# A change to a kernel

A Trainium2 kernel in raw Bass. Each change is traced through the code before it is run; then its result is given, and at the end why.

## The inputs

From the reference program:

~~~python
kernel_name = 'mk_conv_preact_d2_conv_nchw192_c01b93'
~~~

The reference program's inputs, by name, type and shape:

~~~text
x: float32 [32, 192, 64, 64]
L0_conv_w_qk: float32 [384, 192, 1, 1]
L0_conv_b_qk: float32 [384]
L0_conv_w_q5: float32 [192, 1, 5, 5]
L0_conv_b_q5: float32 [192]
L0_conv_w_k5: float32 [192, 1, 5, 5]
L0_conv_b_k5: float32 [192]
L0_conv_w_v: float32 [192, 192, 1, 1]
L0_conv_b_v: float32 [192]
L0_conv_w_cape: float32 [192, 1, 5, 5]
L0_conv_b_cape: float32 [192]
L1_conv_z: float32 [1, 32, 55, 55]
L1_conv_W1: float32 [64, 32]
L1_conv_b1: float32 [64]
L1_conv_f1: float32 [1, 64, 1, 1]
L1_conv_W2: float32 [64, 64]
L1_conv_b2: float32 [64]
L1_conv_f2: float32 [1, 64, 1, 1]
L1_conv_W3: float32 [192, 64]
L1_conv_deltas: float32 [1, 192, 1, 1]
L1_conv_shift: float32 [1, 192, 1, 1]
L1_conv_bias: float32 [1, 192, 1, 1]
L1_conv_distance_map: float32 [1, 1, 55, 55]
~~~

## The kernel

This version passes the check below. Parts that the changes do not touch are left out, as marked.

~~~python
from contextlib import ExitStack
import concourse.bass as bass
from concourse import mybir
F32 = mybir.dt.float32
F32R = mybir.dt.float32r
ALU = mybir.AluOpType
ACT = mybir.ActivationFunctionType
AX = mybir.AxisListType
P = 128
IMAGES, CHANNELS, HEIGHT, WIDTH = 32, 192, 64, 64
PW = 2
WP = WIDTH // PW
WH = WP // 2
HALVES = 2 * IMAGES
C8 = 8
CG = CHANNELS // C8
KC = 2
KP = CHANNELS // KC
QKV = 3 * CHANNELS
NORM_GROUPS = 32
PER_NORM = CHANNELS // NORM_GROUPS
NORM_COUNT = PER_NORM * HEIGHT * WIDTH
EPS = 1e-5
HEADS = 4
HD = CHANNELS // HEADS
# ... lines 26 to 42 left out
def view(ap, offset, dims):
    return bass.AP(tensor=ap.tensor, offset=ap.offset + offset, ap=[ap.ap[0], *dims])
def matmul3(pe, out, w_hi, w_lo, x_hi, x_lo, start, stop):
    pe.matmul(out, w_hi, x_hi, start=start, stop=False)
    pe.matmul(out, w_hi, x_lo, start=False, stop=False)
    return pe.matmul(out, w_lo, x_hi, start=False, stop=stop)
def filter_phase(nc, a, kpad):
    inv2pi, magic = 0.15915494309189535, 12582912.0
    c1, c2 = 6.28125, 0.0019353071795864769
# ... lines 52 to 54 left out
    with ExitStack() as ctx:
        sb = lambda n, s, d=F32: ctx.enter_context(nc.sbuf_tensor(n, s, d))
        sem = lambda n: ctx.enter_context(nc.semaphore(n))
# ... lines 58 to 71 left out
        ps = ctx.enter_context(nc.psum_tensor("f_ps", [P, 8, 512], F32))
        loaded, cleared, products, steps, funcs, stored = (
            sem(n) for n in ("f_loaded", "f_cleared", "f_products", "f_steps", "f_funcs", "f_stored"))
        LOADS = 7
        block = ctx.enter_context(nc.Block())
        @block.sync
        def _(sp):
            for dst, src in ((z[:, :], a["z"]), (w1[:, :], a["w1t"]), (w2[:, :], a["w2t"]),
                             (w3[:, :], a["w3t"]), (hid[:, :], a["hid"]), (chan[:, :, :], a["chan"]),
                             (dist[:, :], a["dist"].partition_broadcast(KP))):
                sp.dma_start(dst, src).then_inc(loaded, 16)
            sp.wait_ge(steps, 28)
            for k in range(KC):
                sp.dma_start(kpad[k * KP:(k + 1) * KP, :], padded[:, k, :]).then_inc(stored, 16)
            sp.wait_ge(stored, 16 * KC)
        @block.gpsimd
        def _(pool):
            pool.memset(padded[:, :, :], 0.0).then_inc(cleared, 1)
        @block.tensor
        def _(pe):
# ... lines 92 to 102 left out
            for k in range(KC):
                if k:
                    pe.wait_ge(steps, 20)
# ... lines 106 to 110 left out
        def _(act):
            act.wait_ge(steps, 1)
            for k in range(KC):
                act.activation(decay[:, k, :], dist[:, :], ACT.Exp, scale=slope[:, k:k + 1]).then_inc(funcs, 1)
            act.wait_ge(steps, 7)
            act.activation(h1[:, :], turns[:, :], ACT.Sin).then_inc(funcs, 1)
            act.wait_ge(steps, 13)
            act.activation(h2[:, :], turns[:, :], ACT.Sin).then_inc(funcs, 1)
        @block.vector
        def _(dve):
            done = [0]
            def step(ins):
                done[0] += 1
                ins.then_inc(steps, 1)
                dve.wait_ge(steps, done[0])
            dve.wait_ge(loaded, 16 * LOADS)
            step(dve.scalar_tensor_tensor(slope[:, :], chan[:, 0, :], -1.0, chan[:, 0, :], ALU.mult, ALU.min))
            for layer in range(2):
                dve.wait_ge(products, layer + 1)
                if layer:
                    dve.wait_ge(funcs, 3)
                for i, (r, n) in enumerate(rows):
                    m = dve.tensor_scalar(arg[:, r * K55:(r + n) * K55], ps[0:HID, i, 0:n * K55],
                                          hid[:, 2 * layer:2 * layer + 1], hid[:, 2 * layer + 1:2 * layer + 2],
                                          ALU.add, ALU.mult)
                step(m)
                step(dve.tensor_scalar(turns[:, :], arg[:, :], inv2pi, magic, ALU.mult, ALU.add))
                step(dve.tensor_scalar(turns[:, :], turns[:, :], magic, None, ALU.subtract))
                step(dve.scalar_tensor_tensor(arg[:, :], turns[:, :], -c1, arg[:, :], ALU.mult, ALU.add))
                step(dve.scalar_tensor_tensor(arg[:, :], turns[:, :], -c2, arg[:, :], ALU.mult, ALU.add))
                step(dve.tensor_scalar(turns[:, :], arg[:, :], pi, -pi, ALU.min, ALU.max))
            dve.wait_ge(cleared, 1)
            for k in range(KC):
                dve.wait_ge(products, 3 + k)
                for i, (r, n) in enumerate(rows):
                    dst = view(padded[:, k, :], (HEIGHT - 1 - PAD55 + r) * U55 + MID55 - PAD55, [[U55, n], [1, K55]])
                    step(dve.scalar_tensor_tensor(
                        dst, decay[:, k, r * K55:(r + n) * K55].rearrange("p (a b) -> p a b", b=K55),
                        chan[:, 1, k:k + 1], ps[0:KP, i, 0:n * K55].rearrange("p (a b) -> p a b", b=K55),
                        ALU.add, ALU.mult))
            centre = (HEIGHT - 1) * U55 + MID55
            assert done[0] == 27, done[0]
            for k in range(KC):
# ... lines 154 to 344 stand in the diff
    STEPS = 3 * C8
    SLOTS = 3
    RING = 8
    with ExitStack() as ctx:
        sb = lambda n, s, d=F32: ctx.enter_context(nc.sbuf_tensor(n, s, d))
        sem = lambda n: ctx.enter_context(nc.semaphore(n))
        raw = {n: sb(f"b_raw_{n}", [P, TILE]) for n in ("v0", "v1", "q", "k")}
        t5 = [sb(f"b_t{i}", [P, HEIGHT * U5]) for i in range(RING)]
        th = [sb(f"b_th{i}", [P, U5 * HEIGHT], F32R) for i in range(SLOTS)]
        tl = [sb(f"b_tl{i}", [P, U5 * HEIGHT], F32R) for i in range(SLOTS)]
        xh = [sb(f"b_xh{i}", [P, N], F32R) for i in range(SLOTS)]
        xl = [sb(f"b_xl{i}", [P, N], F32R) for i in range(SLOTS)]
        bias = sb("b_bias", [P, CG * STEPS])
        ps = ctx.enter_context(nc.psum_tensor("b_ps", [P, SLOTS, 2, 512], F32))
        landed = {n: sem(f"b_landed_{n}") for n in raw}
        stored = {n: sem(f"b_stored_{n}") for n in raw}
        t_landed = [sem(f"b_t_landed{i}") for i in range(RING)]
        passed, b_landed, hi, lo, prod, done = (sem("b_" + n) for n in ("passed", "b_landed", "hi", "lo", "prod", "done"))
        block = ctx.enter_context(nc.Block())
        def channel(tile, c):
            return view(raw[tile][:, :], c * WH, [[C8 * WH, 2], [1, WH], [2 * C8 * WH, IMAGES]])
        def in_order(ap):
            return ap.rearrange("p (a w b) -> p a w b", a=2, w=WH)
        def toeplitz_rows(tile):
# ... lines 369 to 374 left out
        def _(sp):
# ... lines 376 to 380 left out
            def load(n, g):
                sp.dma_start(raw[n][:, :], rows(scratch_in[n], g)).then_inc(landed[n], 16)
            def store(n, g, k):
                sp.wait_ge(done, g * (2 * STEPS) + (2 * C8 * (k + 1) + 2 * SLOTS))
                sp.sem_inc(passed, 1)
                sp.dma_start(rows(scratch_out[n], g), raw[n][:, :]).then_inc(stored[n], 16)
            def group(g, i, m, last):
# ... lines 388 to 390 left out
                if not (last and i == 1):
                    sp.wait_ge(stored["q"], m * 32 + (16 * i + 16))
                    sp.sem_inc(passed, 1)
                    load("q", g + 1)
                store("k", g, 2)
                if not last:
                    sp.wait_ge(stored[v], m * 16 + 16)
                    sp.sem_inc(passed, 1)
                    load(v, g + 2)
                if not (last and i == 1):
                    sp.wait_ge(stored["k"], m * 32 + (16 * i + 16))
                    sp.sem_inc(passed, 1)
# ... lines 403 to 412 left out
            for n in raw:
                sp.wait_ge(stored[n], 16 * CG if n in "qk" else 8 * CG)
        @block.gpsimd
        def _(pool):
            def load(n, r):
                row = a["w5"][bass.ds(n, 1), :]
                src = bass.AP(tensor=row.tensor, offset=row.offset, ap=[[1, PW], [U5, HEIGHT], [1, HEIGHT * U5]])
                pool.dma_start(t5[r][:, :], src).then_inc(t_landed[r], 16)
            for r in range(RING):
                load(r, r)
            with pool.Fori(1, CG * STEPS // RING) as m:
                for r in range(RING):
                    pool.wait_ge(lo, m * (2 * RING) + (2 * r + 1 - 2 * RING))
                    pool.sem_inc(passed, 1)
                    load(m * RING + r, r)
        @block.scalar
        def _(act):
            with act.Fori(0, CG // 2) as gg:
                for j in range(2 * STEPS):
                    (tile, c), p, r = place(j), j % SLOTS, j % RING
                    if c == 0:
                        each = 16 if tile[0] == "v" else 32
                        act.wait_ge(landed[tile], gg * each + (16 if tile[0] == "v" else 16 * (j // STEPS + 1)))
                    act.wait_ge(prod, gg * (2 * STEPS) + (j + 1))
                    act.wait_ge(t_landed[r], gg * (16 * 2 * STEPS // RING) + 16 * (j // RING + 1))
                    act.activation(matrices(th[p][:, :]), toeplitz_rows(t5[r]), ACT.Copy).then_inc(hi, 1)
                    act.activation(in_order(xh[p][:, :]), channel(tile, c), ACT.Copy).then_inc(hi, 1)
        @block.vector
        def _(dve):
# ... lines 442 to 453 left out
            def take(gg, j):
                (tile, c), p = place(j), j % SLOTS
                dve.wait_ge(prod, gg * (2 * STEPS) + (j + SLOTS + 1))
                own = bias[:, bass.ds(gg * (2 * STEPS) + j, 1)]
                if tile[0] != "v":
                    dve.wait_ge(done, gg * (4 * STEPS) + (2 * (j // STEPS * STEPS + c + 1) + 2 * SLOTS))
                for h in range(2):
                    at = lambda t: view(raw[t][:, :], (h * C8 + c) * WH, [[1, WH], [2 * C8 * WH, IMAGES]])
                    src = ps[:, p, h, :].rearrange("p (w b) -> p w b", w=WH)
                    if tile[0] == "v":
                        dve.tensor_scalar(at(tile), src, own, None, ALU.add).then_inc(done, 1)
                    else:
                        dve.scalar_tensor_tensor(at(tile), src, own, at(f"v{j // STEPS}"), ALU.add, ALU.add).then_inc(done, 1)
# ... lines 467 to 478 left out
        def _(pe):
            pe.sem_inc(prod, SLOTS)
            with pe.Fori(0, CG * STEPS // SLOTS) as m:
                n = m * SLOTS
                for p in range(SLOTS):
                    pe.wait_ge(lo, n * 2 + 2 * (p + 1))
                    pe.wait_ge(done, n * 2 + 2 * (p + 1))
                    for d in (0, -1, 1):
                        wt = slice((2 * d + 2 * FAR5) * HEIGHT, (2 * d + 2 * FAR5 + 2) * HEIGHT)
                        for h in range(2):
                            w0, w1 = max(d, h * WH), min(WP + d, (h + 1) * WH)
                            o = ps[:, p, h, (w0 - h * WH) * IMAGES:(w1 - h * WH) * IMAGES]
                            src = slice((w0 - d) * IMAGES, (w1 - d) * IMAGES)
                            last = matmul3(pe, o, th[p][:, wt], tl[p][:, wt], xh[p][:, src], xl[p][:, src],
                                           start=d == 0, stop=d == 1)
                    last.then_inc(prod, 1)
def attention_phase(nc, a, qkv, qkc, x1, stats):
    HALF = CG * C8 * WH
    HW = WH // 2
    PARTS = HW - 1
    with ExitStack() as ctx:
        sb = lambda n, s, d=F32: ctx.enter_context(nc.sbuf_tensor(n, s, d))
        sem = lambda n: ctx.enter_context(nc.semaphore(n))
# ... lines 502 to 514 left out
        st = [sb(f"c_st{i}", [P, NORM_GROUPS * 6]) for i in range(2)]
# ... lines 516 to 519 left out
        ps_o = ctx.enter_context(nc.psum_tensor("c_ps_o", [P, 2, 512], F32))
# ... lines 521 to 525 left out
        passed = sem("c_passed")
# ... lines 527 to 531 left out
        block = ctx.enter_context(nc.Block())
# ... lines 533 to 535 left out
        def _(sp):
# ... lines 537 to 546 left out
            def image(i, first):
# ... lines 548 to 570 left out
        def _(pool):
# ... lines 572 to 773 left out
            def statistics(i, h, k):
                if k == 0:
                    dve.wait_ge(x1_made, i * 16 + ((h + 1) * HW + 2))
                    dve.wait_ge(st_stored[h], i * 16 + 16)
                for g in range(k * NORM_GROUPS // PARTS, (k + 1) * NORM_GROUPS // PARTS):
                    m = dve.bn_stats(st[h][:, g * 6:g * 6 + 6], x1t[h][:, g * PER_NORM * WH:(g + 1) * PER_NORM * WH])
                if k == PARTS - 1:
                    m.then_inc(bn_done, 1)
# ... lines 782 to 814 left out
def stats1_phase(nc, a, stats, norm):
    G = NORM_GROUPS
    BG = IMAGES * G
    with ExitStack() as ctx:
        sb = lambda n, s, d=F32: ctx.enter_context(nc.sbuf_tensor(n, s, d))
        sem = lambda n: ctx.enter_context(nc.semaphore(n))
        st = sb("d_st", [P, HALVES * G * 6])
        ones = sb("d_ones", [P, P])
        pairs = sb("d_pairs", [P, HALVES, G])
        sums = sb("d_sums", [P, IMAGES, G])
        mean = sb("d_mean", [P, IMAGES, G])
        dev = sb("d_dev", [P, IMAGES, G])
        var = sb("d_var", [P, IMAGES, G])
        rstd = sb("d_rstd", [P, IMAGES, G])
        rows = sb("d_rows", [1, G, PER_NORM, 2, IMAGES])
        ps = ctx.enter_context(nc.psum_tensor("d_ps", [P, 4, 512], F32))
        loaded, oned, steps, summed, rooted, stored = (
            sem(n) for n in ("d_loaded", "d_oned", "d_steps", "d_summed", "d_rooted", "d_stored"))
        block = ctx.enter_context(nc.Block())
        flat = lambda t: t[:, :, :].rearrange("p b g -> p (b g)")
# ... lines 835 to 837 left out
        def _(sp):
            sp.dma_start(st[:, :], stats.rearrange("p b h n -> p (b h n)")).then_inc(loaded, 16)
            sp.wait_ge(steps, STEP_VAR + 7)
            sp.dma_start(norm.rearrange("(o c) k b -> o (c k b)", o=1),
                         rows[:, :, :, :, :].rearrange("o g c k b -> o (g c k b)")).then_inc(stored, 16)
            sp.wait_ge(stored, 16)
        @block.gpsimd
        def _(pool):
            pool.memset(ones[:, :], 1.0).then_inc(oned, 1)
        @block.tensor
        def _(pe):
            pe.wait_ge(oned, 1)
            for n, (src, after) in enumerate(((sums, 2), (var, STEP_DEV))):
                pe.wait_ge(steps, after)
                for c in range(2):
                    m = pe.matmul(ps[:, 2 * n + c, :], ones[:, :], flat(src)[:, c * 512:(c + 1) * 512],
                                  start=True, stop=True)
                m.then_inc(summed, 1)
        @block.scalar
        def _(act):
            act.wait_ge(steps, STEP_VAR)
            act.activation(flat(dev), flat(var), ACT.Sqrt).then_inc(rooted, 1)
        @block.vector
        def _(dve):
            done = [0]
            def step(ins):
                done[0] += 1
                ins.then_inc(steps, 1)
                dve.wait_ge(steps, done[0])
            def part(o, h):
                return view(st[:, :], h * G * 6 + o, [[2 * G * 6, IMAGES], [6, G]])
# ... lines 869 to 878 left out
            for h in range(2):
                for e in range(2):
                    step(dve.tensor_tensor(dev[:, :, :], part(3 * e + 1, h), mean[:, :, :], ALU.subtract))
                    step(dve.tensor_tensor(dev[:, :, :], dev[:, :, :], dev[:, :, :], ALU.mult))
                    dst = var if n == 0 else dev
# ... lines 884 to 899 left out
def long_phase(nc, a, x1, norm, kpad, out):
    TILE = IMAGES * 2 * C8 * WH
    N = IMAGES * WH
    FAR = (FAR55 - 1) // 2
    TAPS = 2 * FAR + 1
    UNITS = 3
    STEPS = 2 * C8
    NORMS = 5
    with ExitStack() as ctx:
        sb = lambda n, s, d=F32: ctx.enter_context(nc.sbuf_tensor(n, s, d))
        sem = lambda n: ctx.enter_context(nc.semaphore(n))
# ... lines 911 to 918 left out
        xh = [sb(f"e_xh{s}", [P, N], F32R) for s in range(UNITS)]
        xl = [sb(f"e_xl{s}", [P, N], F32R) for s in range(UNITS)]
        res = [sb(f"e_res{i}", [P, 2, N]) for i in range(2)]
        ps = ctx.enter_context(nc.psum_tensor("e_ps", [P, 2, 4, 512], F32))
        landed = [sem(f"e_landed{i}") for i in range(2)]
        t_landed = [sem(f"e_t_landed{i}") for i in range(2)]
        stored = [sem(f"e_stored{i}") for i in range(2)]
        g_made, normed, hi, lo, prod, taken, done, passed = (
            sem("e_" + n) for n in ("g_made", "normed", "hi", "lo", "prod", "taken", "done", "passed"))
        block = ctx.enter_context(nc.Block())
# ... lines 929 to 932 left out
        def matrices(p, s):
            src, first = ((t[p], PW), (g, PW), (g, 2 * PW))[s]
# ... lines 935 to 938 left out
        def _(sp):
            for i in range(2):
                sp.sem_inc(stored[i], 16)
            def load(g, i, first=False):
                if not first:
                    sp.wait_ge(done, g * (2 * C8) + (4 - 4 * C8 + 2 * C8))
                src = x1[bass.ds(g, 1), :, :, :, :].rearrange("o p b h n -> (o p) (b h n)")
                sp.dma_start(raw[i][:, :], src).then_inc(landed[i], 16)
                src = norm[bass.ds(g * C8, C8), :, :].rearrange("c k b -> (c k b)")
                sp.dma_start(nrm[i][:, :, :, :].rearrange("p c k b -> p (c k b)"), src.partition_broadcast(P)).then_inc(landed[i], 16)
            def store(g):
                with sp.Fori(0, C8 // 2) as m:
                    c = m * 2
                    for p in range(2):
                        sp.wait_ge(done, g * (2 * C8) + c * 2 + (2 * p + 6))
                        dst = out[bass.ds(g * C8 + c + p, 1), :, :].rearrange("o p n -> (o p) n")
# ... lines 955 to 968 left out
        def _(pool):
            def load(c, p):
                row = kpad[bass.ds(c, 1), :]
                src = bass.AP(tensor=row.tensor, offset=row.offset, ap=[[1, PW], [U55, HEIGHT], [1, TL55]])
                pool.dma_start(t[p][:, :], src).then_inc(t_landed[p], 16)
# ... lines 974 to 997 left out
        def _(act):
            with act.Fori(0, CG // 2) as gg:
                for j in range(STEPS):
                    p = j % 2
                    for s in range(UNITS):
                        act.wait_ge(prod, gg * (UNITS * STEPS) + (UNITS * j + s + 1))
                        if s == 0:
                            act.wait_ge(t_landed[p], gg * (16 * C8) + 16 * (j // 2 + 1))
                        if s == 1:
                            act.wait_ge(g_made, gg * STEPS + (j + 1))
                        act.activation(taps(th[s][:, :]), matrices(p, s), ACT.Copy).then_inc(hi, 1)
                        if s == 0:
                            act.wait_ge(normed, gg * (NORMS * STEPS) + NORMS * (j + 1))
                        act.activation(xh[s][:, :], (xs, xn[1], xn[0])[s][:, :], ACT.Copy).then_inc(hi, 1)
        @block.vector
        def _(dve):
            dve.sem_inc(done, 4)
            def normalise(gg, j):
                i, c = j // C8, j % C8
                n = gg * (NORMS * STEPS) + NORMS * j
                if c == 0:
                    dve.wait_ge(landed[i], gg * 32 + 32)
                wide = lambda k: view(nrm[i][:, c, k, :], 0, [[0, 2], [0, WH // 2], [1, IMAGES]])
                for e in range(2):
                    dve.tensor_tensor(in_order(xn[e][:, :]), blocks(i, c, e), wide(0), ALU.mult).then_inc(normed, 1)
                for e in range(2):
                    dve.wait_ge(normed, n + (e + 1))
                    dve.tensor_tensor(in_order(xn[e][:, :]), in_order(xn[e][:, :]), wide(1), ALU.subtract).then_inc(normed, 1)
                dve.wait_ge(normed, n + 4)
                dve.tensor_tensor(xs[:, :], xn[0][:, :], xn[1][:, :], ALU.add).then_inc(normed, 1)
                dve.wait_ge(normed, n + 5)
            def lower(gg, j, s):
                n = gg * (2 * UNITS * STEPS) + 2 * (UNITS * j + s)
                dve.wait_ge(hi, n + 1)
                dve.tensor_tensor(taps(tl[s][:, :]), matrices(j % 2, s), taps(th[s][:, :].bitcast(F32)),
                                  ALU.subtract).then_inc(lo, 1)
                dve.wait_ge(hi, n + 2)
                dve.tensor_tensor(xl[s][:, :], (xs, xn[1], xn[0])[s][:, :], xh[s][:, :].bitcast(F32),
                                  ALU.subtract).then_inc(lo, 1)
            def take(gg, j):
                i, c, p = j // C8, j % C8, j % 2
                dve.wait_ge(prod, gg * (UNITS * STEPS) + UNITS * (j + 2))
                dve.wait_ge(stored[p], gg * (16 * C8) + 16 * (j // 2 + 1))
                for e in range(2):
                    dve.tensor_tensor(in_order(res[p][:, e, :]), in_order(ps[:, p, 0, :]), blocks(i, c, e),
                                      ALU.add).then_inc(taken, 1)
                for e, op in enumerate((ALU.subtract, ALU.add)):
                    dve.wait_ge(taken, gg * (2 * STEPS) + (2 * j + e + 1))
                    dve.tensor_tensor(res[p][:, e, :], res[p][:, e, :], ps[:, p, 1 + e, :], op).then_inc(done, 1)
            def groups(gg, first):
                for j in range(STEPS):
# ... lines 1049 to 1051 left out
                    dve.wait_ge(lo, gg * (2 * UNITS * STEPS) + 2 * UNITS * (j + 1))
# ... lines 1053 to 1058 left out
                groups(gg, False)
            take(CG // 2 - 1, STEPS - 1)
        @block.tensor
        def _(pe):
            pe.sem_inc(prod, UNITS)
            order = sorted(range(-FAR, FAR + 1), key=abs)
            with pe.Fori(0, CHANNELS // 2) as m:
                n = m * 2
                for p in range(2):
                    pe.wait_ge(done, n * 2 + 2 * (p + 1))
                    for s in range(UNITS):
                        pe.wait_ge(lo, n * (2 * UNITS) + 2 * (UNITS * p + s + 1))
                        for d in order:
                            wt = slice((d + FAR) * P, (d + FAR + 1) * P)
                            w0, w1 = max(d, 0), WH + min(d, 0)
                            src = slice((w0 - d) * IMAGES, (w1 - d) * IMAGES)
                            m = matmul3(pe, ps[:, p, s, w0 * IMAGES:w1 * IMAGES], th[s][:, wt], tl[s][:, wt],
                                        xh[s][:, src], xl[s][:, src], start=d == 0, stop=d == order[-1])
                        m.then_inc(prod, 1)
def program(nc, a, out, scratch):
    kpad = scratch("kpad", [CHANNELS, LEN55])
    qkv = [scratch(n, [CG, P, IMAGES, 2, C8 * WH]) for n in ("q", "k", "v")]
    qkc = [scratch(n, [CG, P, IMAGES, 2, C8 * WH]) for n in ("q_conv", "k_conv", "cape")]
    x1 = scratch("x1", [CG, P, IMAGES, 2, C8 * WH])
# ... lines 1083 to 1092 stand in the diff
    long_phase(nc, a, x1, norm, kpad, out)
def kernel(**inputs):
    import numpy as np
    import concourse.bacc as bacc
    from concourse.bass_utils import run_bass_kernel_spmd
    f = {k: np.asarray(v) for k, v in inputs.items()}
# ... lines 1099 to 1107 stand in the diff
    for s, name in enumerate(names):
        r0 = HEIGHT - 1 - PAD5
        rows[:, s, :, r0:r0 + K5, 1:1 + K5] = f["L0_conv_w_" + name].reshape(CG, C8, K5, K5)
    chan = np.stack([f["L1_conv_" + n].reshape(KC, KP).T for n in ("deltas", "shift", "bias")], axis=1)
    arrays = {
# ... lines 1113 to 1119 stand in the diff
        "dist": f["L1_conv_distance_map"][0, 0, ::-1, ::-1].reshape(K55 * K55),
        "w1t": f["L1_conv_W1"].T,
        "w2t": f["L1_conv_W2"].T,
# ... lines 1123 to 1129 stand in the diff
    nc = bacc.Bacc("TRN2", target_bir_lowering=False, num_devices=1)
    a = {k: nc.dram_tensor(f"in_{k}", v.shape, F32, kind="ExternalInput").ap() for k, v in arrays.items()}
    out = nc.dram_tensor("out", (CHANNELS, P, WP * IMAGES), F32, kind="ExternalOutput").ap()
    program(nc, a, out, lambda name, shape: nc.dram_tensor(name, shape, F32, kind="Internal").ap())
    r = run_bass_kernel_spmd(nc, [{f"in_{k}": v for k, v in arrays.items()}], core_ids=[0])
    y = r.results[0]["out"].reshape(CHANNELS, PW, HEIGHT, 2, WH, IMAGES)
    return np.ascontiguousarray(y.transpose(5, 0, 2, 4, 3, 1).reshape(IMAGES, CHANNELS, HEIGHT, WIDTH))
~~~

## The check

Each version is built for the chip and then run in the instruction-level simulator with its race detector on. The run must end, and the outputs must be finite and agree with the reference within bounds. A version can fail by a data race, a semaphore race, a deadlock, NaN or inf, wrong values, a read of memory that it has not written, or a refusal by the build. The simulator fills memory that was never written with NaN and refuses most reads of bytes that still belong to an earlier tile.

## Change 1, to the kernel above

~~~diff
--- before.py
+++ after.py
@@ -154,191 +154,248 @@
                 m = dve.tensor_tensor(padded[:, k, centre:centre + 1], padded[:, k, centre:centre + 1],
                                       chan[:, 2, k:k + 1], ALU.add)
             step(m)
-def stats0_phase(nc, a, rstd, shift):
-    TILES = IMAGES * KC
-    FM = 512
-    NS = HEIGHT * WIDTH // FM
-    SUB = 2 * NS
-    with ExitStack() as ctx:
-        sb = lambda n, s, d=F32: ctx.enter_context(nc.sbuf_tensor(n, s, d))
-        sem = lambda n: ctx.enter_context(nc.semaphore(n))
-        xt = sb("s_x", [KP, 4, HEIGHT * WIDTH])
-        st = sb("s_stats", [KP, TILES, NS * 6])
-        mask = sb("s_mask", [KP, KP])
-        mean = sb("s_mean", [KP, TILES])
-        dev = sb("s_dev", [KP, TILES, SUB])
-        var = sb("s_var", [KP, TILES])
-        t = sb("s_t", [KP, TILES])
-        ps = ctx.enter_context(nc.psum_tensor("s_ps", [P, 2, 512], F32))
-        landed = [sem(f"s_landed{i}") for i in range(4)]
-        used, masked, steps, summed, rooted = (sem(n) for n in ("s_used", "s_masked", "s_steps", "s_summed", "s_rooted"))
-        block = ctx.enter_context(nc.Block())
-        @block.sync
-        def _(sp):
-            sp.dma_start(mask[:, :], a["mask"]).then_inc(masked, 16)
-            sp.sem_inc(used, 4)
-            with sp.Fori(0, IMAGES // 2) as m:
-                i = m * 2
-                for j in range(4):
-                    sp.wait_ge(used, i * 2 + (j + 1))
-                    src = a["x_ch"][bass.ds(i + j // 2, 1), (j % 2) * KP:(j % 2 + 1) * KP, :, :]
-                    sp.dma_start(xt[:, j, :], src.rearrange("o c w n -> (o c) (w n)")).then_inc(landed[j], 16)
-        @block.vector
-        def _(dve):
-            with dve.Fori(0, IMAGES // 2) as m:
-                i = m * 2
-                for j in range(4):
-                    dve.wait_ge(landed[j], i * 8 + 16)
-                    for s in range(NS):
-                        m = dve.bn_stats(st[:, bass.ds(i * 2 + j, 1), s * 6:s * 6 + 6], xt[:, j, s * FM:(s + 1) * FM])
-                    m.then_inc(used, 1)
-            dve.wait_ge(used, TILES + 4)
-            done = [0]
-            def step(ins):
-                done[0] += 1
-                ins.then_inc(steps, 1)
-                dve.wait_ge(steps, done[0])
-            flat = st[:, :, :].rearrange("p t s -> p (t s)")
-            part = lambda o: view(flat, o, [[NS * 6, TILES], [3, SUB]])
-            wide = lambda v: view(v, 0, [[1, TILES], [0, SUB]])
-            step(dve.tensor_reduce(t[:, :], part(1), AX.X, ALU.add))
-            dve.wait_ge(summed, 1)
-            step(dve.tensor_scalar(mean[:, :], ps[0:KP, 0, 0:TILES], 1.0 / (PER_NORM * SUB), None, ALU.mult))
-            step(dve.tensor_tensor(dev[:, :, :], part(1), wide(mean[:, :]), ALU.subtract))
-            step(dve.tensor_tensor(dev[:, :, :], dev[:, :, :], dev[:, :, :], ALU.mult))
-            step(dve.scalar_tensor_tensor(dev[:, :, :], dev[:, :, :], FM / 2.0, part(2), ALU.mult, ALU.add))
-            step(dve.tensor_reduce(t[:, :], dev[:, :, :], AX.X, ALU.add))
-            dve.wait_ge(summed, 2)
-            step(dve.tensor_scalar(var[:, :], ps[0:KP, 1, 0:TILES], 1.0 / NORM_COUNT, EPS, ALU.mult, ALU.add))
-            dve.wait_ge(rooted, 1)
-            step(dve.reciprocal(rstd[:, :], t[:, :]))
-            newton(dve, step, rstd[:, :], var[:, :], t[:, :])
-            step(dve.scalar_tensor_tensor(shift[:, :], mean[:, :], -1.0, rstd[:, :], ALU.mult, ALU.mult))
-        @block.tensor
-        def _(pe):
-            pe.wait_ge(masked, 16)
-            for n, after in enumerate((1, 6)):
-                pe.wait_ge(steps, after)
-                pe.matmul(ps[0:KP, n, 0:TILES], mask[:, :], t[:, :], start=True, stop=True).then_inc(summed, 1)
-        @block.scalar
-        def _(act):
-            act.wait_ge(steps, 7)
-            act.activation(t[:, :], var[:, :], ACT.Sqrt).then_inc(rooted, 1)
 def newton(dve, step, y, v, t):
     step(dve.tensor_tensor(t, y, y, ALU.mult))
     step(dve.tensor_tensor(t, t, v, ALU.mult))
     step(dve.tensor_scalar(t, t, -0.5, 1.5, ALU.mult, ALU.add))
     step(dve.tensor_tensor(y, y, t, ALU.mult))
-def project_phase(nc, a, rstd, shift, qkv):
+def project_phase(nc, a, qkv):
     PX = WH * P
     NC = QKV // 2
+    REST = CHANNELS - P
+    BIAS_HI, BIAS_LO = 96, REST
     SLOTS = 4
+    PAIRS = WH // 2
+    FM = 512
+    CHUNKS = PX // FM
+    PARTS = 2 * 2 * CHUNKS
+    STEPS = 16
     with ExitStack() as ctx:
         sb = lambda n, s, d=F32: ctx.enter_context(nc.sbuf_tensor(n, s, d))
         sem = lambda n: ctx.enter_context(nc.semaphore(n))
-        x = [sb(f"a_x{i}", [KP, KC, PX]) for i in range(2)]
-        xh = [sb(f"a_xh{i}", [KP + 1, KC, PX], F32R) for i in range(2)]
-        xl = [sb(f"a_xl{i}", [KP, KC, PX], F32R) for i in range(2)]
-        w = sb("a_w", [KP + 1, KC, QKV])
-        wh = sb("a_wh", [KP + 1, KC, QKV], F32R)
-        wl = sb("a_wl", [KP + 1, KC, QKV], F32R)
-        tok = [sb(f"a_tok{i}", [P, QKV, WH]) for i in range(2)]
+        x_first = [[sb(f"a_x_first{i}{h}", [P, PX]) for h in range(2)] for i in range(2)]
+        x_rest = [sb(f"a_x_rest{i}", [P, PX]) for i in range(2)]
+        first_hi = [sb(f"a_first_hi{h}", [P, PX], F32R) for h in range(2)]
+        first_lo = [sb(f"a_first_lo{h}", [P, PX], F32R) for h in range(2)]
+        rest_both = [sb(f"a_rest_both{h}", [P, PX], F32R) for h in range(2)]
+        rest_hi = [sb(f"a_rest_hi{h}", [BIAS_HI + 1, PX], F32R) for h in range(2)]
+        tok = [[sb(f"a_tok{h}{c}", [P, NC, WH]) for c in range(2)] for h in range(2)]
+        w_hi = sb("a_w_hi", [P, QKV], F32R)
+        w_lo = sb("a_w_lo", [P, QKV], F32R)
+        w_rest = sb("a_w_rest", [P, QKV], F32R)
+        w_rest_lo = sb("a_w_rest_lo", [BIAS_HI + 1, QKV], F32R)
+        mask = sb("a_mask", [P, 2, 2, P])
+        st = sb("a_st", [P, 3, CHUNKS * 6])
+        dev = sb("a_dev", [P, 3, 2 * CHUNKS])
+        t, mean, var, rstd, shift = (sb("a_" + n, [P, 2]) for n in ("t", "mean", "var", "rstd", "shift"))
         ps = ctx.enter_context(nc.psum_tensor("a_ps", [P, SLOTS, 2, 512], F32))
+        sums = lambda o: ps[:, SLOTS - 1, 1, 508 + o:509 + o]
+        w_src = tok[1][1][:, 0:3 * QKV // WH, :].rearrange("p a b -> p (a b)")
+        src = [w_src[:, n * QKV:(n + 1) * QKV] for n in range(3)]
         w_landed, w_split, ones = sem("a_w_landed"), sem("a_w_split"), sem("a_ones")
         x_landed = [sem(f"a_x_landed{i}") for i in range(2)]
-        x_free, normed, hi, lo, parts_free, prod, prod_free = (
-            sem(n) for n in ("a_x_free", "a_normed", "a_hi", "a_lo", "a_parts_free", "a_prod", "a_prod_free"))
-        stored = [sem(f"a_stored{i}") for i in range(2)]
+        stored = [sem(f"a_stored{i}") for i in range(4)]
+        steps, summed, rooted, normed, hi, copied, lo, prod, prod_free, bn, passed = (sem("a_" + n) for n in (
+            "steps", "summed", "rooted", "normed", "hi", "copied", "lo", "prod", "prod_free", "bn", "passed"))
         block = ctx.enter_context(nc.Block())
         @block.sync
         def _(sp):
-            sp.dma_start(w[:, :, :], a["w_qkv"]).then_inc(w_landed, 16)
-            sp.sem_inc(x_free, 2)
-            with sp.Fori(0, IMAGES) as i:
+            def load(i, par):
                 for h in range(2):
-                    sp.wait_ge(x_free, i * 2 + (h + 1))
-                    src = a["x_ch"][bass.ds(i, 1), :, h, :]
-                    sp.dma_start(x[h][:, :, :], src.rearrange("o (k c) n -> c (o k) n", k=KC)).then_inc(x_landed[h], 16)
+                    sp.dma_start(x_first[par][h][:, :], a["x_ch"][bass.ds(i, 1), 0:P, h, :].rearrange("o c n -> (o c) n")
+                                 ).then_inc(x_landed[par], 16)
+                    sp.dma_start(x_rest[par][h * REST:(h + 1) * REST, :],
+                                 a["x_ch"][bass.ds(i, 1), P:CHANNELS, h, :].rearrange("o c n -> (o c) n")
+                                 ).then_inc(x_landed[par], 16)
+            def image(i, par, more):
+                if more:
+                    sp.wait_ge(lo, i * 4 + 4)
+                    sp.sem_inc(passed, 1)
+                    load(i + 2, par)
+                for h in range(2):
+                    for c in range(2):
+                        u = 2 * h + c
+                        sp.wait_ge(prod_free, i * 32 + (PAIRS * (u + 1) + SLOTS))
+                        sp.sem_inc(passed, 1)
+                        out = [(0, 0, CHANNELS), (1, 0, NC - CHANNELS)] if c == 0 else \
+                            [(1, NC - CHANNELS, CHANNELS), (2, 0, CHANNELS)]
+                        o = 0
+                        for s, c0, c1 in out:
+                            dst = qkv[s][c0 // C8:c1 // C8, :, bass.ds(i, 1), h, :].rearrange("g p o n -> p (g o) n")
+                            piece = tok[h][c][:, o:o + c1 - c0, :].rearrange("p (g c) w -> p g (c w)", c=C8)
+                            sp.dma_start(dst, piece).then_inc(stored[u], 16)
+                            o += c1 - c0
+            for n, w in enumerate(("w_first", "w_rest", "w_bias")):
+                sp.dma_start(src[n], a[w]).then_inc(w_landed, 16)
+            sp.dma_start(mask[:, :, :, :], a["mask"]).then_inc(w_landed, 16)
+            for par in range(2):
+                load(par, par)
+            with sp.Fori(0, IMAGES // 2 - 1) as m:
+                for par in range(2):
+                    image(m * 2 + par, par, True)
+            for par in range(2):
+                image(IMAGES - 2 + par, par, False)
+            for u in range(4):
+                sp.wait_ge(stored[u], 32 * (IMAGES + 1))
         @block.gpsimd
         def _(pool):
+            for u in range(4):
+                pool.sem_inc(stored[u], 32)
             for h in range(2):
-                pool.memset(xh[h][KP:KP + 1, :, :].bitcast(F32), 1.0).then_inc(ones, 1)
+                pool.memset(rest_hi[h][REST:BIAS_HI + 1, :].bitcast(F32), 1.0).then_inc(ones, 1)
+            with pool.Fori(0, IMAGES) as i:
+                for h in range(2):
+                    pool.wait_ge(hi, i * 4 + 2 * (h + 1))
+                    pool.sem_inc(passed, 1)
+                    pool.tensor_copy(rest_hi[h][0:REST, :], rest_both[h][h * REST:(h + 1) * REST, :]).then_inc(copied, 1)
         @block.vector
         def _(dve):
-            dve.wait_ge(w_split, 1)
-            dve.tensor_tensor(wl[:, :, :], w[:, :, :], wh[:, :, :].bitcast(F32), ALU.subtract).then_inc(w_split, 1)
-            with dve.Fori(0, IMAGES) as i:
-                for h in range(2):
-                    dve.wait_ge(x_landed[h], i * 16 + 16)
-                    for k in range(KC):
-                        dve.tensor_scalar(x[h][:, k, :], x[h][:, k, :], rstd[:, bass.ds(i * KC + k, 1)],
-                                          shift[:, bass.ds(i * KC + k, 1)], ALU.mult, ALU.add).then_inc(normed, 1)
-                    dve.wait_ge(hi, i * 2 + (h + 1))
-                    dve.wait_ge(parts_free, i * 2 + (h + 1))
-                    m = dve.tensor_tensor(xl[h][:, :, :], x[h][:, :, :], xh[h][0:KP, :, :].bitcast(F32), ALU.subtract)
-                    m.then_inc(lo, 1)
-                    dve.wait_ge(lo, i * 2 + (h + 1))
-                    dve.sem_inc(x_free, 1)
+            dve.wait_ge(w_split, 2)
+            dve.tensor_tensor(w_lo[:, :], src[0], w_hi[:, :].bitcast(F32), ALU.subtract).then_inc(w_split, 1)
+            dve.tensor_tensor(w_rest_lo[:, :], src[2][0:BIAS_HI + 1, :], w_rest_lo[:, :].bitcast(F32), ALU.subtract).then_inc(w_split, 1)
+            def statistics(m, par, i):
+                done = [0]
+                def step(ins):
+                    done[0] += 1
+                    ins.then_inc(steps, 1)
+                    dve.wait_ge(steps, i * STEPS + done[0])
+                part = lambda o, n0, n1: view(st[:, n0, :], o, [[3, 2 * CHUNKS * (n1 - n0)]])
+                flat = lambda n0, n1: dev[:, n0:n1, :].rearrange("p a b -> p (a b)")
+                def reduce(source):
+                    dve.tensor_reduce(t[:, 0:1], source(0, 2), AX.X, ALU.add)
+                    step(dve.tensor_reduce(t[:, 1:2], source(2, 3), AX.X, ALU.add))
+                dve.wait_ge(x_landed[par], m * 64 + 64)
+                for n, tile in enumerate((x_first[par][0], x_first[par][1], x_rest[par])):
+                    for k in range(CHUNKS):
+                        last = dve.bn_stats(st[:, n, k * 6:k * 6 + 6], tile[:, k * FM:(k + 1) * FM])
+                last.then_inc(bn, 1)
+                dve.wait_ge(bn, i + 1)
+                reduce(lambda n0, n1: part(1, n0, n1))
+                dve.wait_ge(summed, i * 2 + 1)
+                for k in range(2):
+                    step(dve.tensor_scalar(mean[:, k:k + 1], sums(k), 1.0 / (PER_NORM * PARTS), None, ALU.mult))
+                for k, (n0, n1) in enumerate(((0, 2), (2, 3))):
+                    step(dve.tensor_scalar(flat(n0, n1), part(1, n0, n1), mean[:, k:k + 1], None, ALU.subtract))
+                step(dve.tensor_tensor(flat(0, 3), flat(0, 3), flat(0, 3), ALU.mult))
+                step(dve.scalar_tensor_tensor(flat(0, 3), flat(0, 3), FM / 2.0, part(2, 0, 3), ALU.mult, ALU.add))
+                reduce(flat)
+                assert done[0] == 8
+                dve.wait_ge(summed, i * 2 + 2)
+                for k in range(2):
+                    step(dve.tensor_scalar(var[:, k:k + 1], sums(k + 2), 1.0 / NORM_COUNT, EPS, ALU.mult, ALU.add))
+                dve.wait_ge(rooted, i + 1)
+                step(dve.reciprocal(rstd[:, :], t[:, :]))
+                newton(dve, step, rstd[:, :], var[:, :], t[:, :])
+                step(dve.scalar_tensor_tensor(shift[:, :], mean[:, :], -1.0, rstd[:, :], ALU.mult, ALU.mult))
+                assert done[0] == STEPS
+            def split(i, par, h):
+                tiles = [(x_first[par][h], 0)] + ([(x_rest[par], 1)] if h == 0 else [])
+                for tile, k in tiles:
+                    dve.tensor_scalar(tile[:, :], tile[:, :], rstd[:, k:k + 1], shift[:, k:k + 1],
+                                      ALU.mult, ALU.add).then_inc(normed, 1)
+                dve.wait_ge(hi, i * 4 + (2 * h + 1))
+                dve.tensor_tensor(first_lo[h][:, :], x_first[par][h][:, :], first_hi[h][:, :].bitcast(F32),
+                                  ALU.subtract).then_inc(lo, 1)
+                dve.wait_ge(hi, i * 4 + (2 * h + 2))
+                own = slice(h * REST, (h + 1) * REST)
+                other = slice((1 - h) * REST, (2 - h) * REST)
+                dve.tensor_tensor(rest_both[h][other, :], x_rest[par][own, :], rest_both[h][own, :].bitcast(F32),
+                                  ALU.subtract).then_inc(lo, 1)
+            statistics(0, 0, 0)
+            split(0, 0, 0)
+            with dve.Fori(0, IMAGES // 2 - 1) as m:
+                i = m * 2
+                split(i, 0, 1)
+                statistics(m, 1, i + 1)
+                split(i + 1, 1, 0)
+                split(i + 1, 1, 1)
+                statistics(m + 1, 0, i + 2)
+                split(i + 2, 0, 0)
+            i = IMAGES - 2
+            split(i, 0, 1)
+            statistics(IMAGES // 2 - 1, 1, i + 1)
+            split(i + 1, 1, 0)
+            split(i + 1, 1, 1)
         @block.scalar
         def _(act):
-            act.wait_ge(w_landed, 16)
-            act.activation(wh[:, :, :], w[:, :, :], ACT.Copy).then_inc(w_split, 1)
+            act.wait_ge(w_landed, 64)
+            act.activation(w_hi[:, :], src[0], ACT.Copy)
+            act.activation(w_rest[:, :], src[1], ACT.Copy).then_inc(w_split, 1)
+            act.activation(w_rest_lo[:, :], src[2][0:BIAS_HI + 1, :], ACT.Copy).then_inc(w_split, 1)
+            act.wait_ge(w_split, 4)
+            act.activation(w_rest_lo[BIAS_HI:BIAS_HI + 1, :], src[2][BIAS_HI:BIAS_HI + 1, :], ACT.Copy).then_inc(w_split, 1)
             act.sem_inc(prod_free, SLOTS)
-            for h in range(2):
-                act.sem_inc(stored[h], 48)
-            def split(i, h):
-                act.wait_ge(normed, i * 4 + 2 * (h + 1))
-                act.wait_ge(parts_free, i * 2 + (h + 1))
-                act.activation(xh[h][0:KP, :, :], x[h][:, :, :], ACT.Copy).then_inc(hi, 1)
-            def take(i, h, n0, n1):
-                for n in range(n0, n1):
-                    act.wait_ge(prod, i * 32 + (h * WH + n + 1))
-                    dst = tok[h][:, :, n].rearrange("p (a c) -> p a c", a=2)
-                    act.activation(dst, ps[:, n % SLOTS, :, 0:NC], ACT.Copy).then_inc(prod_free, 1)
+            def root(i):
+                act.wait_ge(steps, i * STEPS + 10)
+                act.activation(t[:, :], var[:, :], ACT.Sqrt).then_inc(rooted, 1)
+            def split(i, par, h):
+                act.wait_ge(prod, i * 32 + 16 * (h + 1))
+                act.wait_ge(normed, i * 3 + (2 + h))
+                act.activation(first_hi[h][:, :], x_first[par][h][:, :], ACT.Copy).then_inc(hi, 1)
+                own = slice(h * REST, (h + 1) * REST)
+                act.activation(rest_both[h][own, :], x_rest[par][own, :], ACT.Copy).then_inc(hi, 1)
+            def take(i, k):
+                u, n = k // PAIRS, k % PAIRS
+                if n == 0:
+                    act.wait_ge(stored[u], i * 32 + 32)
+                act.wait_ge(prod, i * 32 + (k + 33))
+                dst = view(tok[u // 2][u % 2][:, :, :].rearrange("p a b -> p (a b)"), 2 * n, [[1, 2], [WH, NC]])
+                act.activation(dst, ps[:, k % SLOTS, :, 0:NC], ACT.Copy).then_inc(prod_free, 1)
+            def image(i, par, last):
+                for k in range(4 * PAIRS):
+                    take(i, k)
+                    if k == 1:
+                        split(i, par, 1)
+                    if not last and k == 2 * PAIRS + 2:
+                        root(i + 1)
+                    if not last and k == 2 * PAIRS + 6:
+                        split(i + 1, 1 - par, 0)
+            root(0)
+            split(0, 0, 0)
+            with act.Fori(0, IMAGES // 2 - 1) as m:
+                for par in range(2):
+                    image(m * 2 + par, par, False)
+            image(IMAGES - 2, 0, False)
+            image(IMAGES - 1, 1, True)
+        @block.tensor
+        def _(pe):
+            def group_sums(i, n):
+                pe.wait_ge(steps, i * STEPS + (1, 8)[n])
+                for o in range(2):
+                    for k in range(2):
+                        m = pe.matmul(sums(2 * n + o), mask[:, k, o, :], t[:, k:k + 1], start=k == 0, stop=k == 1)
+                m.then_inc(summed, 1)
             def image(i, last):
                 for h in range(2):
-                    act.wait_ge(stored[h], i * 48 + 48)
-                    take(i, h, 0, WH // 2)
-                    if h == 0:
-                        split(i, 1)
-                    elif not last:
-                        split(i + 1, 0)
-                    take(i, h, WH // 2, WH)
-                    act.wait_ge(prod_free, i * 32 + ((h + 1) * WH + SLOTS))
-                    for s in range(3):
-                        dst = qkv[s][:, :, bass.ds(i, 1), h, :].rearrange("g p o n -> p (g o) n")
-                        src = tok[h][:, s * CHANNELS:(s + 1) * CHANNELS, :].rearrange("p (g c) w -> p g (c w)", c=C8)
-                        act.dma_start(dst, src).then_inc(stored[h], 16)
-            split(0, 0)
-            with act.Fori(0, IMAGES - 1) as i:
+                    pe.wait_ge(lo, i * 4 + 2 * (h + 1))
+                    pe.wait_ge(copied, i * 2 + (h + 1))
+                    for c in range(2):
+                        for n in range(PAIRS):
+                            k = (2 * h + c) * PAIRS + n
+                            if not last and k == 2 * PAIRS - 2:
+                                group_sums(i + 1, 0)
+                            if not last and k == 2 * PAIRS + 1:
+                                group_sums(i + 1, 1)
+                            pe.wait_ge(prod_free, i * 32 + (k + 1))
+                            oc = slice(c * NC, (c + 1) * NC)
+                            for b in range(2):
+                                out = ps[:, k % SLOTS, b, 0:NC]
+                                px = slice((2 * n + b) * P, (2 * n + b + 1) * P)
+                                pe.matmul(out, first_hi[h][:, px], w_hi[:, oc], start=True, stop=False)
+                                pe.matmul(out, first_hi[h][:, px], w_lo[:, oc], start=False, stop=False)
+                                pe.matmul(out, first_lo[h][:, px], w_hi[:, oc], start=False, stop=False)
+                                pe.matmul(out, rest_both[h][:, px], w_rest[:, oc], start=False, stop=False)
+                                m = pe.matmul(out, rest_hi[h][:, px], w_rest_lo[:, oc], start=False, stop=True)
+                            m.then_inc(prod, 1)
+            pe.sem_inc(prod, 32)
+            pe.wait_ge(w_landed, 64)
+            for n in range(2):
+                group_sums(0, n)
+            pe.wait_ge(w_split, 5)
+            pe.wait_ge(ones, 2)
+            with pe.Fori(0, IMAGES - 1) as i:
                 image(i, False)
             image(IMAGES - 1, True)
-            for h in range(2):
-                act.wait_ge(stored[h], 48 * (IMAGES + 1))
-        @block.tensor
-        def _(pe):
-            pe.sem_inc(parts_free, 2)
-            pe.wait_ge(w_split, 2)
-            pe.wait_ge(ones, 2)
-            with pe.Fori(0, IMAGES) as i:
-                for h in range(2):
-                    pe.wait_ge(hi, i * 2 + (h + 1))
-                    pe.wait_ge(lo, i * 2 + (h + 1))
-                    for n in range(WH):
-                        pe.wait_ge(prod_free, i * 32 + (h * WH + n + 1))
-                        px = slice(n * P, (n + 1) * P)
-                        for c in range(2):
-                            out = ps[:, n % SLOTS, c, 0:NC]
-                            oc = slice(c * NC, (c + 1) * NC)
-                            for k in range(KC):
-                                r = KP + k
-                                pe.matmul(out, xh[h][0:r, k, px], wh[0:r, k, oc], start=k == 0, stop=False)
-                                pe.matmul(out, xh[h][0:r, k, px], wl[0:r, k, oc], start=False, stop=False)
-                                m = pe.matmul(out, xl[h][:, k, px], wh[0:KP, k, oc], start=False, stop=k == 1)
-                        m.then_inc(prod, 1)
-                        if n == WH - 1:
-                            pe.wait_ge(prod, i * 32 + (h + 1) * WH)
-                            pe.sem_inc(parts_free, 1)
 def depthwise_phase(nc, a, qkv, qkc):
     TILE = IMAGES * 2 * C8 * WH
     N = IMAGES * WP
@@ -1083,10 +1140,7 @@
     stats = scratch("stats", [P, IMAGES, 2, NORM_GROUPS * 6])
     norm = scratch("norm", [CHANNELS, 2, IMAGES])
     filter_phase(nc, a, kpad)
-    with nc.sbuf_tensor("rstd0", [KP, IMAGES * KC], F32) as rstd, \
-            nc.sbuf_tensor("shift0", [KP, IMAGES * KC], F32) as shift:
-        stats0_phase(nc, a, rstd, shift)
-        project_phase(nc, a, rstd, shift, qkv)
+    project_phase(nc, a, qkv)
     depthwise_phase(nc, a, qkv, qkc)
     attention_phase(nc, a, qkv, qkc, x1, stats)
     stats1_phase(nc, a, stats, norm)
@@ -1099,9 +1153,13 @@
     x = f["x"]
     split = x.reshape(IMAGES, CHANNELS, HEIGHT, 2, WH, PW)
     w = np.concatenate([f["L0_conv_w_qk"].reshape(2 * CHANNELS, CHANNELS), f["L0_conv_w_v"].reshape(CHANNELS, CHANNELS)])
-    w_qkv = np.zeros((KP + 1, KC, QKV), np.float32)
-    w_qkv[:KP] = w.T.reshape(KC, KP, QKV).transpose(1, 0, 2)
-    w_qkv[KP, KC - 1] = np.concatenate([f["L0_conv_b_qk"], f["L0_conv_b_v"]])
+    rest = w.T[P:]
+    w_bias = np.zeros((P, QKV), np.float32)
+    w_bias[:CHANNELS - P] = rest
+    w_bias[[CHANNELS - P, 96]] = np.concatenate([f["L0_conv_b_qk"], f["L0_conv_b_v"]])
+    channels = (np.arange(P), P + np.arange(P) % (CHANNELS - P))
+    mask = np.stack([np.stack([(k[:, None] // PER_NORM == o[None] // PER_NORM) for o in channels], 1)
+                     for k in channels], 1).astype(np.float32)
     w5 = np.zeros((CG, 3, C8, LEN5), np.float32)
     rows = w5[:, :, :, :(2 * HEIGHT - 1) * U5].reshape(CG, 3, C8, 2 * HEIGHT - 1, U5)
     names = ("cape", "q5", "k5")
@@ -1113,7 +1171,9 @@
         "x_ch": split.transpose(0, 1, 3, 4, 5, 2).reshape(IMAGES, CHANNELS, 2, WH * P),
         "x_tok": split.reshape(IMAGES, CG, C8, HEIGHT, 2, WH, PW).transpose(1, 6, 3, 0, 4, 2, 5)
         .reshape(CG, P, IMAGES, 2, C8 * WH),
-        "w_qkv": w_qkv,
+        "w_first": w.T[:P],
+        "w_rest": np.concatenate([rest, rest]),
+        "w_bias": w_bias,
         "w5": w5.reshape(CG * 3 * C8, LEN5),
         "bias5": np.stack([f["L0_conv_b_" + n].reshape(CG, C8) for n in names], axis=1).reshape(CG * 3 * C8),
         "z": f["L1_conv_z"][0, :, ::-1, ::-1].reshape(EMB, K55 * K55),
@@ -1123,7 +1183,7 @@
         "w3t": f["L1_conv_W3"].T,
         "hid": np.stack([f["L1_conv_" + n].reshape(HID) for n in ("b1", "f1", "b2", "f2")], axis=1),
         "chan": chan,
-        "mask": np.kron(np.eye(KP // PER_NORM), np.ones((PER_NORM, PER_NORM))).astype(np.float32),
+        "mask": mask,
         "ident": np.eye(P, dtype=np.float32),
     }
     arrays = {k: np.ascontiguousarray(v) for k, v in arrays.items()}
~~~

### Trace

**Step 1: hunks in order.**
- `stats0_phase` is removed, with its tiles, `s_ps` and its semaphores. Statistics move into `project_phase`.
- `project_phase` has new tiles `x_first`, `x_rest`, `first_hi/lo`, `rest_both`, `rest_hi`, four `tok`, four weight tiles, `mask`, `st`, `dev` and five [P,2] tiles. `ps` keeps 4 slots × 2 banks, and `sums(o)` is column 508+o of slot 3, half 1.
- SP now issues loads and stores. Pool does the ones rows and `rest_hi` copies. DVE does statistics and splits. ACT does weights, roots, splits and takes. PE does group sums and five matmuls per output.
- `program` drops `rstd0` and `shift0`. The host builds `w_first`, `w_rest`, `w_bias` and a four-way `mask`.

**Step 2: space.** WH=16, PX=2048, NC=288, PAIRS=8, CHUNKS=4. There are fourteen 8192 B tiles, or 114688 B. `tok` takes 4×18432 = 73728 B, weights 4×2304 = 9216 B, `mask` 2048 B and the small tiles 288+96+40 B. The sum is 200104 B against about 212992 B usable, so it fits. PSUM is all 8 banks, which leaves no separate bank for the sums.

**Step 3: weight preparation.** SP adds 4×16 to `w_landed`, and ACT waits 64. ACT brings `w_split` to 2. DVE waits 2 and makes `w_lo` (3) and the in-place `w_rest_lo` (4). ACT waits 4, rewrites row 96 (5), and PE waits 5. Row 64 ends as the bias remainder and row 96 as the rounded bias; rows 65 to 95 are zero against ones. `rest_hi[h][REST:BIAS_HI + 1]` supplies the ones. `src` lies in `tok[1][1]`, and ACT first overwrites that at u=3, after its wait for `w_split` 4. Bias and weights are right.

**Step 4: statistics arithmetic.** Each channel gives 2 halves × 4 chunks × 2 parts = 16 = `PARTS / 1`, matching `PER_NORM * PARTS`. `x_rest` holds 64 channels twice, and the mask uses `P + p % 64` for them, so group 126..131 is joined through both k terms. Axes come out as [P,k,o,P], which matches `mask[:, k, o, :]`. Step counts: 1 + 2 + 2 + 1 + 1 + 1 = 8, then 2 + 1 + 4 + 1 = 16. Both asserts hold, and `root` at 10 sees both halves of `var`.

**Step 5: x tiles.** Could a load overwrite data in use? `load(i + 2, par)` waits `lo` at i*4+4. DVE reaches that after waiting `hi` at i*4+4, so both ACT reads have finished too. `x_landed` gains 64 per image of its parity, and the wait is m*64+64. `normed` gains 3 per image; ACT waits 3i+2 and 3i+3. This is ordered.

**Step 6: split tiles.** PE starts `prod` at 32. ACT's split of h waits i*32+16(h+1); for i=1, h=0 that is 48, which is image 0's first 16 units. At i=0 the seed meets it. Pool's copy into `rest_hi` follows that `hi`, and PE waits `copied`. DVE's lo half goes to the other 64 partitions, with both inputs starting at the same partition. These reuses close through `prod`.

**Step 7: output tiles.** `stored[u]` starts at 32 and gains 32 per image. ACT waits i*32+32, hence all of image i-1's stores. SP waits `prod_free` at i*32+8(u+1)+4, exactly the takes of that quarter. Pieces 192+96 and 96+192 cover all 576 channels.

**Step 8: can it stall?** For image i+1, PE sends sums at k=14 and k=17. ACT needs `steps` 10 only after take 18, and splits after take 22, when `prod` i*32+48 (unit 15) is already due. DVE needs `hi` for (i,1), given after take 1. No cycle appears.

**Step 9: who else uses the sums bank?** `sums` lies at `ps[:, SLOTS - 1, 1, ...]`; outputs with k%4=3 use columns 0:288 of the same bank. Columns are disjoint, but the Trainium skill's PSUM page says two engines accessing one bank and quadrant collide even at disjoint columns, and asks for guarding by bank.
At k=14 `group_sums(i + 1, 0)` runs before that unit's `prod_free` wait. The last such wait, for k=13, was i*32+14; less the seed of 4, that proves takes 0 to 9. Slot 3 was filled at k=11, and take 11 needs `prod_free` i*32+16. Does `steps` (i+1)*16+1 prove it instead? DVE gets there after `split(i, ..., 1)`, whose `hi` comes after take 1, plus `x_landed`. Neither follows take 11. ACT may therefore read `ps[:, 3, :, 0:288]` while PE writes columns 508 and 509.

**Step 10: the DVE reads of the sums.** After `summed`, DVE reads `sums(0)` and `sums(1)`. PE goes on to k=14 and k=15; unit 15 waits only i*32+16, takes 0 to 11. No PE wait names the `steps` of those reads, so unit 15's `start=True` write enters the bank beside them. It also clears that bank's written bits; data survive, so values alone are not spoiled by the clear.

**Step 11: second pair.** At k=17 the proven takes are 0 to 12, while slot 3 was refilled at k=15. `steps` 8 follows the DVE reads but not take 15. Then DVE reads `sums(2)` and `sums(3)` while unit 19 waits only for takes up to 15. The same gap appears twice more. In image 0's own sums it is closed, since PE waits `lo` 2 first.

**Step 12: weighing.** Arithmetic, space and tile reuse hold. What remains are four unordered pairs in one bank, from the first loop image on, by ACT or DVE against PE. Bytes are disjoint, so a byte-only view would pass. With bank conflicts counted as races, the forecast is a data race, first at `group_sums(i + 1, 0)` against take 11 or at the DVE sums read against unit 15.

Verdict before the run: it fails with a data race (chance of passing: 40 in 100).

### Result

The version failed with a data race.

~~~text
PsumBankConflict: PSUM bank conflict (core 0): PE WRITE(a_ps) and the earlier Activation READ(a_ps) both use PSUM bank 7, partitions 0-31, and nothing orders them: the earlier instruction is Activation instruction #25 and engine PE is only synchronized with Activation instructions through #23.
Prior Instruction I-895 : ACT Activation wait:S[a_prod]>=R[Activation_tmp_892] out=[dt.float32@a_tok01_set+6:[[4608, 128], [1, 2], [16, 288]]] in=[dt.float32@a_ps_set+3072:[[4096, 128], [512, 2], [1, 288]], 0, 1, 0] func=ActivationFunctionType.Copy  update:S[a_prod_free]++1
Current Instruction I-1532 :  PE Matmult wait:S[a_steps]>=R[PE_tmp_1529] out=[dt.float32@a_ps_set+4092:[[4096, 128], [1, 1]]] in=[dt.float32@a_t_set:[[2, 128], [1, 1]], dt.float32@a_mask_set:[[512, 128], [1, 128]]] start_tensor_calc=True stop_tensor_calc=False tile_size=(128, 128) tile_position=(0, 0) 
~~~

## Trying a fix

Step 9 found it. The message's `a_tok01_set+6` read is take 11; `a_ps_set+4092` is `sums(0)`, written by `group_sums(i + 1, 0)` at k=14. Activation #23 against #25 is take 9 against take 11. Steps 10 and 11 name the other gaps, mended too.

~~~diff
--- before.py
+++ after.py
@@ -374,7 +374,13 @@
                             k = (2 * h + c) * PAIRS + n
                             if not last and k == 2 * PAIRS - 2:
+                                pe.wait_ge(prod_free, i * 32 + 2 * PAIRS)
                                 group_sums(i + 1, 0)
+                            if not last and k == 2 * PAIRS - 1:
+                                pe.wait_ge(steps, (i + 1) * STEPS + 3)
                             if not last and k == 2 * PAIRS + 1:
+                                pe.wait_ge(prod_free, i * 32 + (2 * PAIRS + SLOTS))
                                 group_sums(i + 1, 1)
+                            if not last and k == 2 * PAIRS + 3:
+                                pe.wait_ge(steps, (i + 1) * STEPS + 10)
                             pe.wait_ge(prod_free, i * 32 + (k + 1))
                             oc = slice(c * NC, (c + 1) * NC)
~~~

`prod_free` at 16 and 20 past i*32 covers takes 11 and 15. `steps` at 3 and 10 covers both pairs of DVE reads before units 15 and 19, and so before ACT's takes 15 and 19. The new risk is a deadlock, but DVE reaches step 10 without `root`, after `split(i, par, 1)`, whose `hi` follows take 1. Takes 11 and 15 need only issued units. A later, hidden fault in an unexercised part of the phase is the main remaining risk. Chance of passing: 87 in 100.

The patched version passed the check.

The pass confirms that the four added waits order both pairs of sums against the takes and the DVE reads without a deadlock; the patched version was not run on a chip. It cures the fault and gives up PE running ahead at those points: unit 15's `b` = 0 half also waits. No run tested each wait alone. The forecast's "Takes 11 and 15 need only issued units" is false: they also follow waits on `stored` and, through the split after take 1, `normed`. Those waits rest on new waits of earlier images only, never on those of the same image, so no cycle forms.

## Why change 1 failed

The deciding rule is in the message and in the Trainium skill's PSUM page: two engines may not use one bank and quadrant at once, even at disjoint columns. The removed `stats0_phase` had its own `s_ps` and no projection takes beside it. A chip is exposed too: if the accesses overlap, that page gives `PSUM_COLLISION`, status 1004 and mostly wrong read data (not run).

The trace in hindsight. Step 9 decided it. Steps 3 to 8 hold, and recounting gives the same 200104 B, 8 and 16 `steps`, and takes 12 and 15 of step 11. The result settles step 12's doubt whether disjoint columns would pass. The further pairs of steps 10 and 11 follow from the printed waits, but no run shows them failing, since the check stopped at the first pair. Step 12's count of four is too low, and its "by ACT or DVE against PE" too narrow. The DVE reads of `sums(0)` and `sums(1)` are also unordered with takes 11 and 15, and those of `sums(2)` and `sums(3)` with take 15, and the same page counts two reads by different engines in one bank and quadrant as a collision. In the patched version the waits on `prod_free` and `steps` order the four pairs and these ACT and DVE reads as well.

To carry over. When a small matmul result is tucked into spare columns of a PSUM bank that a pipeline also uses, convert each wait before it into the last finished read, seed subtracted, and check every other engine's access to that whole bank in the 32-partition quadrants that the small result touches, reads against reads included.
